# A change to a kernel

A Trainium2 kernel in raw Bass. Each change is traced through the code before it is run; then its result is given, and at the end why.

## The inputs

The reference program's inputs, by name, type and shape:

~~~text
x: float32 [16, 128, 512]
ctx_2048: float32 [16, 128, 512]
mask_BxS2_ik0: int32 [16, 128]
mask_Bx1xSxS2_ff0: float32 [16, 1, 128, 128]
L0_xattn_Wg: float32 [64, 128]
L0_xattn_bg: float32 [64]
L0_xattn_Wtheta: float32 [64, 128]
L0_xattn_btheta: float32 [64]
L0_xattn_Wphi: float32 [64, 128]
L0_xattn_bphi: float32 [64]
L0_xattn_Wz: float32 [128, 64]
L0_xattn_bz: float32 [128]
L0_xattn_gamma: float32 [128]
L0_xattn_beta: float32 [128]
L1_xattn_q_w: float32 [512, 512]
L1_xattn_q_b: float32 [512]
L1_xattn_kv_w: float32 [512, 1024]
L1_xattn_kv_b: float32 [1024]
L1_xattn_out_w: float32 [512, 512]
L1_xattn_out_b: float32 [512]
L1_xattn_postnorm_w: float32 [512]
L1_xattn_mlp_w1: float32 [512, 2048]
L1_xattn_mlp_b1: float32 [2048]
L1_xattn_mlp_w2: float32 [2048, 512]
L1_xattn_mlp_b2: float32 [512]
L2_xattn_ln1_w: float32 [512]
L2_xattn_ln1_b: float32 [512]
L2_xattn_ln2_w: float32 [512]
L2_xattn_ln2_b: float32 [512]
L2_xattn_maa_x: float32 [512]
L2_xattn_maa_w1: float32 [512, 160]
L2_xattn_maa_w2: float32 [5, 32, 512]
L2_xattn_maa_stack: float32 [1, 5, 512]
L2_xattn_time_decay: float32 [512]
L2_xattn_td_w1: float32 [512, 64]
L2_xattn_td_w2: float32 [64, 512]
L2_xattn_u: float32 [32, 16, 1]
L2_xattn_Wr: float32 [512, 512]
L2_xattn_Wk: float32 [512, 512]
L2_xattn_Wv: float32 [512, 512]
L2_xattn_Wg: float32 [512, 512]
L2_xattn_Wo: float32 [512, 512]
L2_xattn_gn_w: float32 [512]
L2_xattn_gn_b: float32 [512]
L2_xattn_ffn_maa_k: float32 [512]
L2_xattn_ffn_maa_r: float32 [512]
L2_xattn_Wfk: float32 [512, 512]
L2_xattn_Wfr: float32 [512, 512]
L2_xattn_Wfv: float32 [512, 512]
L3_xattn_Wq: float32 [512, 512]
L3_xattn_bq: float32 [512]
L3_xattn_Wk: float32 [512, 128]
L3_xattn_bk: float32 [128]
L3_xattn_Wv: float32 [512, 128]
L3_xattn_bv: float32 [128]
L3_xattn_Wo: float32 [512, 512]
L3_xattn_bo: float32 [512]
L3_xattn_gamma: float32 [512]
L3_xattn_beta: float32 [512]
~~~

## The kernel

This version passes the check below. Parts that the changes do not touch are left out, as marked.

~~~python
from contextlib import ExitStack
import concourse.bass as bass
from concourse import mybir
F32 = mybir.dt.float32
F32R = mybir.dt.float32r
I32 = mybir.dt.int32
ALU = mybir.AluOpType
ACT = mybir.ActivationFunctionType
AX = mybir.AxisListType
B = 16
P = 128
D = 512
# ... lines 13 to 30 left out
class Ring:
    def __init__(self, ready, free, banks, per_batch):
        self.ready, self.free, self.banks, self.per_batch = ready, free, banks, per_batch
# ... lines 34 to 40 left out
    def written(self, i, k):
        return i * self.per_batch + k
# ... lines 43 to 64 left out
        self.ready, self.free, self.bank, self.front, self.loop = ready, free, bank, front, loop
# ... lines 66 to 71 left out
        self.ready, self.free, self.bank = lane.ready, lane.free, lane.bank
        self.claim, self.made, self.read = before + 1, before + 1, before + 2
def layer0(nc, a, PS, sem, C, cols, rows, rows1, ident, hsum, halfs, s_const, s_ident, bn, load_x1, load_ctx1, l0_out,
           weights1, s_w1):
    stats, mv, bnt, s_bnv = bn
    with ExitStack() as ctx:
# ... lines 78 to 84 left out
        thetaT = sb("theta", [P, D])
# ... lines 86 to 104 left out
        S = {k: (sem(f"l0_{k}_psum_ready"), sem(f"l0_{k}_psum_free")) for k in rings}
        def ring(k):
            return Ring(*S[k], *rings[k])
        with nc.Block() as block:
            @block.sync
            def _(sp):
                G = ring("g")
# ... lines 112 to 126 left out
                with sp.Fori(1, B) as i:
                    sp.wait_ge(G.ready, G.written(i - 1, 1))
# ... lines 129 to 140 left out
                for w, name in zip(weights1, ("q_w", "k_w", "v_w", "out_w", "mlp_w1", "mlp_w2")):
                    for piece in range(w.shape[1] * w.shape[2] // (NC * D)):
                        k += 1
                        pool.wait_ge(s_in, 32 * (k + 1))
                        part = (slice(None), slice(None), slice(piece * D, (piece + 1) * D)) if w.shape[1] == NC else \
                            (slice(None), slice(piece * NC, (piece + 1) * NC))
                        pool.dma_start(w[part], a[name][part]).then_inc(s_w1, 16)
                pool.wait_ge(s_hsum, 48)
                pool.wait_ge(s_w1, 16 * k)
            @block.tensor
            def _(pe):
                for k in rings:
                    pe.sem_inc(S[k][1], len(rings[k][0]))
                pe.sem_inc(s_store, 16)
                TP, G, F, T, U, O = (ring(k) for k in ("tp", "g", "f", "t", "u", "o"))
                pe.wait_ge(s_w0, 80)
                pe.wait_ge(s_ident, 3)
                def theta_phi(i):
                    TP.begin(i)
                    pe.wait_ge(s_in, 32 * i + 32)
                    for n, x in ((0, xin), (1, cin)):
                        b = TP.next()
                        pe.wait_ge(TP.free, TP.count)
                        nc.tensor.matmul(PS[b][:, :], w0[:, n * P:(n + 1) * P], x[:, :], start=True, stop=True)\
                            .then_inc(TP.ready, 1)
                def g_proj(i):
                    G.begin(i)
                    b = G.next()
                    pe.wait_ge(G.free, G.count)
                    for j in range(NC):
                        mm = nc.tensor.matmul(PS[b][:, j * CI:(j + 1) * CI], xin[:, j * P:(j + 1) * P], w0[:, 2 * P:2 * P + CI],
                                              start=True, stop=True)
                    mm.then_inc(G.ready, 1)
                def scores(i, chunks):
                    if 0 in chunks:
                        F.begin(i)
                        pe.wait_ge(TP.free, TP.read(i, 2))
                    for n, c in enumerate(chunks):
                        b = F.next()
                        pe.wait_ge(F.free, F.count)
                        half = slice(n * HALF, (n + 1) * HALF)
                        nc.tensor.matmul(PS[b][:, :], phiT[half, c * P:(c + 1) * P], thetaT[half, :], start=True, stop=True)\
                            .then_inc(F.ready, 1)
                def turn_probs(i, chunks):
                    if 0 in chunks:
                        T.begin(i)
                        U.begin(i)
                    for c in chunks:
                        r = (T, U)[c % 2]
                        b = r.next()
                        pe.wait_ge(r.free, r.count)
                        pe.wait_ge(s_norm, NC * i + c + 1)
                        for j in range(NC):
                            mm = nc.tensor.transpose(PS[b][:, j * P:(j + 1) * P], probs[:, c, j * P:(j + 1) * P], ident[:, :])
                        mm.then_inc(r.ready, 1)
                def out_y(i):
                    O.begin(i)
                    b = O.next()
                    pe.wait_ge(O.free, O.count)
                    pe.wait_ge(G.free, G.read(i, 1))
                    pe.wait_ge(T.free, T.read(i, 2))
                    pe.wait_ge(U.free, U.read(i, 2))
                    for j in range(NC // 2):
                        for n in range(2):
                            k = n * NC // 2 + j
                            mm = nc.tensor.matmul(PS[b][n * HALF:(n + 1) * HALF, :], g[:, k, :], probsT[:, k, :],
                                                  start=(j == 0), stop=(j == NC // 2 - 1))
                    mm.then_inc(O.ready, 1)
                def out_z(i):
                    b = O.next()
                    pe.wait_ge(O.free, O.count)
                    pe.wait_ge(O.free, O.read(i, 1))
                    nc.tensor.matmul(PS[b][:, :], wz[:, :], y[:, :], start=True, stop=True).then_inc(O.ready, 1)
                theta_phi(0)
                g_proj(0)
                scores(0, (0, 1))
                scores(0, (2, 3))
                theta_phi(1)
                g_proj(1)
                with pe.Fori(1, B - 1) as i:
# ... lines 221 to 229 stand in the diff
                scores(B - 1, (0, 1))
                turn_probs(B - 2, (2, 3))
                out_y(B - 2)
                scores(B - 1, (2, 3))
                out_z(B - 2)
                turn_probs(B - 1, (0, 1))
                turn_probs(B - 1, (2, 3))
                out_y(B - 1)
                out_z(B - 1)
            @block.scalar
            def _(act):
                TP, G, F, U, O = (ring(k) for k in ("tp", "g", "f", "u", "o"))
                act.wait_ge(s_const, 48)
                def theta(i):
                    TP.begin(i)
                    b = TP.next()
                    act.wait_ge(TP.ready, TP.count)
                    nc.scalar.activation(thetaT[:, :], PS[b][:, :], ACT.Identity, bias=bias2[:, 0:1]).then_inc(TP.free, 1)
                def phi(i):
                    b = TP.next()
# ... lines 250 to 255 stand in the diff
                    nc.scalar.activation(g[:, :, :], PS[b][:, 0:NC * CI].rearrange("p (j o) -> p j o", j=NC), ACT.Copy)\
                        .then_inc(G.free, 1)
                def exp(i, c):
                    if c == 0:
                        F.begin(i)
                    b = F.next()
                    act.wait_ge(s_nmax, NC * i + c + 1)
                    nc.scalar.activation(probs[:, c, :], PS[b][:, :], ACT.Exp, bias=nmax[:, c:c + 1],
                                         accum_out=rsum[:, c:c + 1]).then_inc(F.free, 1)
                def copy_probsT3(i):
                    U.begin(i)
                    U.next()
                    b = U.next()
                    act.wait_ge(U.ready, U.count)
                    nc.scalar.activation(probsT[:, :, 3 * P:NC * P], PS[b][:, :].rearrange("p (j i) -> p j i", j=NC), ACT.Copy)\
                        .then_inc(U.free, 1)
                def copy_y(i):
                    O.begin(i)
                    b = O.next()
                    act.wait_ge(O.ready, O.count)
                    nc.scalar.activation(y[:, :], PS[b][:, :], ACT.Identity, bias=C("bg")).then_inc(O.free, 1)
                def copy_z(i):
                    b = O.next()
                    act.wait_ge(O.ready, O.count)
                    act.wait_ge(s_store, 16 * i + 16)
                    if not isinstance(i, int) or i > 0:
                        act.wait_ge(s_stat, i)
                    nc.scalar.activation(wy[:, :], PS[b][:, :], ACT.Identity, bias=C("bz")).then_inc(O.free, 1)
                    act.wait_ge(O.free, O.read(i, 2))
                    act.dma_start(l0_out[i], wy[:, :]).then_inc(s_store, 16)
                theta(0)
                phi(0)
                copy_g(0)
                exp(0, 0)
                exp(0, 1)
                exp(0, 2)
                exp(0, 3)
                theta(1)
                phi(1)
                def batch(i, last=False):
# ... lines 296 to 303 stand in the diff
                    exp(i, 2)
                    exp(i, 3)
                    copy_z(i - 1)
                batch(1)
                with act.Fori(2, B - 1) as i:
                    batch(i)
                batch(B - 1, True)
                copy_probsT3(B - 1)
                copy_y(B - 1)
                copy_z(B - 1)
                act.wait_ge(s_store, 16 * (B + 1))
            @block.vector
            def _(dve):
                F, T, U, O = ring("f"), ring("t"), ring("u"), ring("o")
                def maximum(i, c):
                    if c == 0:
                        F.begin(i)
                    b = F.next()
                    dve.wait_ge(F.ready, F.count)
                    nc.vector.tensor_reduce(nmax[:, c:c + 1], PS[b][:, :], AX.X, ALU.max, negate=True)\
                        .then_inc(s_nmax, 1)
                def normalise(i, c):
                    dve.wait_ge(F.free, F.read(i, c + 1))
                    nc.vector.reciprocal(rinv[:, c:c + 1], rsum[:, c:c + 1]).then_inc(s_rinv, 1)
                    dve.wait_ge(s_rinv, NC * i + c + 1)
                    nc.vector.tensor_scalar(probs[:, c, :], probs[:, c, :], rinv[:, c:c + 1], None, ALU.mult)\
                        .then_inc(s_norm, 1)
                def copy_probsT(i, c):
                    r = (T, U)[c % 2]
                    if c < 2:
                        r.begin(i)
                    b = r.next()
                    dve.wait_ge(r.ready, r.count)
                    nc.vector.tensor_copy(probsT[:, :, c * P:(c + 1) * P],
                                          PS[b][:, :].rearrange("p (j i) -> p j i", j=NC)).then_inc(r.free, 1)
                def statistics(i):
                    dve.wait_ge(O.free, O.read(i, 2))
                    nc.vector.bn_stats(stats[:, i, :], wy[:, :]).then_inc(s_stat, 1)
                for c in range(NC):
                    maximum(0, c)
                for c in range(NC):
                    normalise(0, c)
                def batch(i, first=False):
                    copy_probsT(i - 1, 0)
                    copy_probsT(i - 1, 1)
                    maximum(i, 0)
                    maximum(i, 1)
                    copy_probsT(i - 1, 2)
                    normalise(i, 0)
                    normalise(i, 1)
                    if not first:
                        statistics(i - 2)
                    maximum(i, 2)
                    maximum(i, 3)
                    normalise(i, 2)
                    normalise(i, 3)
                batch(1, True)
                with dve.Fori(2, B) as i:
                    batch(i)
                copy_probsT(B - 1, 0)
                copy_probsT(B - 1, 1)
                copy_probsT(B - 1, 2)
                statistics(B - 2)
                statistics(B - 1)
                dve.wait_ge(s_stat, B)
def layer1(nc, a, PS, sem, C, R, cols_of, ident, halfs, bn_scale, bn_shift, bn, inputs, load_x, load_ctx, loaded, l1_out,
           weights, early, s_early, s_w2, norm, norm_sems):
    stats, mv, bnt, s_bnv = bn
    wyin, xin, maski, hT = inputs
    s_in, s_ctx, s_mask = loaded
    q_w, k_w, v_w, out_w, mlp_w1, mlp_w2 = weights
    x2, row12, st62, mv2, ve2, rstd2, nx2, xaT2, sx2, z2 = norm
    s_x, s_var1, s_rstd1, s_nx1, s_first1, s_z, s_wvm, s_wv, s_dveN, s_stored1 = norm_sems
    NK = 2
    NG = H1 // 2
    HQ = P // D1
    NB = P // D1
    HH = H1 // 2
    MOVES = 16 * NB * NK
    def pair(g):
        return [8 * (g // HQ) + g % HQ, 8 * (g // HQ) + HQ + g % HQ]
    with ExitStack() as ctx:
# ... lines 386 to 436 left out
        S = {k: (sem(f"l1_{k}_psum_ready"), sem(f"l1_{k}_psum_free")) for k in rings}
# ... lines 438 to 441 left out
        def slot(i, name):
            if isinstance(i, int) and i == 0:
                return next(u for u in A.values() if name in u.front).at_front(name)
            u = next(u for u in A.values() if name in u.loop)
            return u.at_loop(i, name, BEHIND[u.bank] if isinstance(i, int) and i == B else 0)
        def latents_slot(i):
            if isinstance(i, int) and i == 0:
# ... lines 449 to 452 left out
        with nc.Block() as block:
            @block.sync
            def _(sp):
                def move_probs(i):
                    O.begin(i)
                    if not isinstance(i, int) or i > 0:
                        sp.wait_ge(O.ready, O.written(i - 1, 1))
# ... lines 460 to 473 left out
                O = ring("o")
# ... lines 475 to 502 left out
            def _(pool):
                O = ring("o")
# ... lines 505 to 508 left out
                def latents_b2(i):
                    pool.wait_ge(s_lat, i + 1)
                    if not isinstance(i, int) or i > 0:
                        pool.wait_ge(s_latb2, i)
                    nc.gpsimd.tensor_tensor(latb2n[:, :], lat[:, :], R("b2"), ALU.add).then_inc(s_latb2n, 1)
                def latents_out_b(i):
                    if not isinstance(i, int) or i > 0:
# ... lines 516 to 520 left out
                def next_latents_b2(i):
                    pool.wait_ge(s_latb2n, i + 1)
                    if not isinstance(i, int) or i > 0:
# ... lines 524 to 552 left out
            def _(pe):
                for k in rings:
                    pe.sem_inc(S[k][1], len(rings[k][0]))
                for u in A.values():
                    pe.sem_inc(u.free, 1)
                SR, O = (ring(k) for k in "so")
# ... lines 559 to 590 left out
                def values(i, n):
                    if isinstance(i, int) and i == 0 and n == 0:
                        pe.wait_ge(s_ctx, 16)
                    u = slot(i, f"v{n}")
                    ps = claim(u)
                    for c in range(NC):
                        mm = nc.tensor.matmul(ps[:, :], hT[:, c, n * P:(n + 1) * P], v_w[:, c, :],
                                              start=(c == 0), stop=(c == NC - 1))
                    mm.then_inc(u.ready, 1)
# ... lines 600 to 610 left out
                            rows = slice(D1 * q, D1 * q + D1)
                            mm = nc.tensor.matmul(PS[q][:, e * 256:(e + 1) * 256], qT[rows, c, :], kT[rows, c, :],
                                                  start=True, stop=True)
                            if e == 1:
                                mm.then_inc(SR.ready, 1)
                def attend(i):
                    O.begin(i)
                    b = O.next()
                    pe.wait_ge(O.free, O.count)
                    for half in range(2):
                        pe.wait_ge(s_probsT, MOVES * (2 * i + half + 1))
                        pe.sem_inc(s_hold1, 1)
                        for c in (2 * half, 2 * half + 1):
                            for n in range(NK):
                                for q in range(HQ):
                                    h = HQ * c + q
                                    mm = nc.tensor.matmul(PS[b][D1 * q:D1 * (q + 1), c * P:(c + 1) * P], v[:, n, h, :],
                                                          probsT[:, n, :, h, :], start=(n == 0), stop=(n == NK - 1))
                    mm.then_inc(O.ready, 1)
                def project(i):
                    b = O.next()
                    pe.wait_ge(O.free, O.count)
                    pe.wait_ge(s_attnT, i + 1)
                    for c in range(NC):
                        mm = nc.tensor.matmul(PS[b][:, :], attnT[:, c, :], out_w[:, c, :], start=(c == 0), stop=(c == NC - 1))
                    mm.then_inc(O.ready, 1)
                def turn_normed(i):
                    u = slot(i + 1, "tn")
                    ps = claim(u)
                    pe.wait_ge(s_an, i + 1)
                    for c in range(NC):
                        mm = nc.tensor.transpose(ps[:, c * P:(c + 1) * P], an[:, c * P:(c + 1) * P], ident[:, :])
                    mm.then_inc(u.ready, 1)
                def hidden(i, j):
                    if j == 0:
                        copied(slot(i + 1, "tn"))
                    u = slot(i + 1, f"h{j}")
                    ps = claim(u)
                    for f in range(4):
                        m = 4 * j + f
                        for c in range(NC):
                            mm = nc.tensor.matmul(ps[:, f * P:(f + 1) * P], mlp_w1[:, c, m * P:(m + 1) * P],
                                                  nT[:, c, :], start=(c == 0), stop=(c == NC - 1))
                    mm.then_inc(u.ready, 1)
                def mlp_out(i, j):
                    u = slot(i + 1, "out")
                    if j == 0:
                        claim(u)
                    copied(slot(i + 1, f"h{j}"))
                    for f in range(4 * j, 4 * j + 4):
                        mm = nc.tensor.matmul(PS[u.bank][:, :], gT[:, f, :], mlp_w2[:, f, :], start=(f == 0), stop=(f == NF - 1))
                    if j == 3:
                        mm.then_inc(u.ready, 1)
                def batch(i, first=False, last=False):
                    queries(i)
                    if first:
                        keys(i, 0)
                        keys(i, 1)
                    attend(i - 1)
                    if not first:
                        keys(i, 0)
                    project(i - 1)
                    if not first:
                        keys(i, 1)
                    values(i, 0)
                    turn_normed(i - 1)
                    values(i, 1)
                    scores(i, 0)
                    hidden(i - 1, 0)
                    scores(i, 1)
                    for j in range(1, 4):
                        hidden(i - 1, j)
                    for j in range(3):
                        mlp_out(i - 1, j)
                    if not last:
                        turn_latents(i + 1)
                    mlp_out(i - 1, 3)
                values(0, 0)
                turn_latents(0)
                queries(0)
# ... lines 691 to 698 stand in the diff
                    batch(i)
                batch(B - 1, last=True)
                attend(B - 1)
                project(B - 1)
                turn_normed(B - 1)
                for j in range(4):
                    hidden(B - 1, j)
                pe.wait_ge(s_nx1, 1)
                pe.wait_ge(SR.free, SR.read(B - 1, NG))
                for c in range(NC):
                    mm = nc.tensor.transpose(PS[0][:, c * P:(c + 1) * P], nx2[:, c * P:(c + 1) * P], ident[:, :])
                mm.then_inc(s_turn2, 1)
                for j in range(4):
                    mlp_out(B - 1, j)
            @block.scalar
            def _(act):
                SR, O = (ring(k) for k in "so")
                act.wait_ge(s_ones, 1)
                def batch_norm(i, first=False):
                    act.wait_ge(s_in, 32 * i + 32)
                    if first:
                        act.wait_ge(s_bnv, 6)
                    else:
                        act.wait_ge(s_latb2n, i)
                        act.wait_ge(s_latb, i)
                    nc.scalar.activation(lat[:, :], wyin[:, :], ACT.Identity, bias=bn_shift[:, :], scale=bn_scale[:, :])\
                        .then_inc(s_bn, 1)
                def made(u):
                    act.wait_ge(u.ready, u.made)
                    return PS[u.bank]
                def copy_latents(i):
                    u = latents_slot(i)
                    ps = made(u)
                    nc.scalar.activation(hT[:, :, P:2 * P], ps[:, :].rearrange("p (c t) -> p c t", c=NC), ACT.Copy).then_inc(u.free, 1)
                def copy_q(i):
                    u = slot(i, "q")
                    ps = made(u)
                    for c in range(NC):
                        ac = nc.scalar.activation(qT[:, c, :], ps[:, c * P:(c + 1) * P], ACT.Identity, bias=C("q_b", c))
                    ac.then_inc(u.free, 1)
                def copy_k(i, half):
                    u = slot(i, f"k{half}")
                    ps = made(u)
                    for e in range(2):
                        c = 2 * half + e
                        ac = nc.scalar.activation(kT[:, c, :], ps[:, e * 256:(e + 1) * 256], ACT.Identity, bias=C("k_b", c))
                    ac.then_inc(u.free, 1)
                def copy_v(i, n):
                    u = slot(i, f"v{n}")
                    ps = made(u)
                    nc.scalar.activation(v[:, n, :, :], ps[:, :].rearrange("p (h d) -> p h d", h=H1), ACT.Copy).then_inc(u.free, 1)
                def gelu(i, j):
                    u = slot(i + 1, f"h{j}")
                    ps = made(u)
                    for f in range(4):
                        ac = nc.scalar.activation(gT[:, 4 * j + f, :], ps[:, f * P:(f + 1) * P], ACT.Gelu_apprx_tanh,
                                                  bias=C("b1", 4 * j + f))
                    ac.then_inc(u.free, 1)
                def exps(i, g):
                    act.wait_ge(SR.free, SR.read(i, g + 1))
                    for h in pair(g):
                        ac = nc.scalar.activation(probs[:, h, :], probs[:, h, :], ACT.Exp, bias=nmax[:, h:h + 1],
                                                  scale=-1.0, accum_out=rsum[:, h:h + 1])
                    ac.then_inc(s_exp, 1)
                def squares(i):
                    act.wait_ge(O.free, O.read(i, 2))
                    nc.scalar.activation(sq[:, :], ao[:, :], ACT.Square, accum_out=ss[:, :]).then_inc(s_ss, 1)
                def store(i):
                    u = slot(i + 1, "out")
                    act.wait_ge(u.free, u.read)
                    act.dma_start(l1_out[i], xo[:, :]).then_inc(s_store, 16)
                def batch(i, last=False):
                    copy_q(i)
                    copy_k(i, 0)
                    squares(i - 1)
                    copy_k(i, 1)
                    for n in range(NK):
                        copy_v(i, n)
                    if not last:
                        batch_norm(i + 1)
                    for g in range(4):
                        exps(i, g)
                    gelu(i - 1, 0)
                    for j in range(2):
                        exps(i, 4 + 2 * j)
                        exps(i, 5 + 2 * j)
                        gelu(i - 1, 1 + j)
                    gelu(i - 1, 3)
                    if not last:
                        copy_latents(i + 1)
                    store(i - 1)
                batch_norm(0, True)
                copy_v(0, 0)
                copy_latents(0)
                copy_q(0)
                copy_k(0, 0)
                copy_k(0, 1)
                batch_norm(1)
# ... lines 797 to 805 stand in the diff
                squares(B - 1)
                for j in range(4):
                    gelu(B - 1, j)
                act.wait_ge(s_turn2, 1)
                for c in range(NC):
                    ac = nc.scalar.activation(xaT2[:, c, 1:P + 1], PS[0][:, c * P:(c + 1) * P], ACT.Identity,
                                              bias=C("ln1_b", c), scale=C("ln1_w", c))
                ac.then_inc(s_xa2, 1)
                store(B - 1)
            @block.vector
            def _(dve):
                SR, O = (ring(k) for k in "so")
                dve.wait_ge(s_ones, 1)
                def batch_norm_factors():
                    nc.vector.bn_aggr(mv[:, :], stats[:, :, :].rearrange("p b s -> p (b s)")).then_inc(s_bnv, 1)
                    dve.wait_ge(s_bnv, 1)
                    nc.vector.tensor_scalar(bnt[:, 0:1], mv[:, 1:2], 1e-5, None, ALU.add).then_inc(s_bnv, 1)
                    dve.wait_ge(s_bnv, 3)
                    nc.vector.tensor_scalar(bn_scale[:, :], bnt[:, 1:2], C("bn_gamma"), None, ALU.mult).then_inc(s_bnv, 1)
                    dve.wait_ge(s_bnv, 4)
                    nc.vector.tensor_scalar(bn_shift[:, :], mv[:, 0:1], bn_scale[:, :], -1.0, ALU.mult, ALU.mult)\
                        .then_inc(s_bnv, 1)
                    dve.wait_ge(s_bnv, 5)
                    nc.vector.tensor_scalar(bn_shift[:, :], bn_shift[:, :], C("bn_beta"), None, ALU.add).then_inc(s_bnv, 1)
                def mask(i):
                    dve.wait_ge(s_mask, 16 * i + 16)
                    nc.vector.tensor_scalar(negm[:, 0:P], maski[:, :], 0.0, -NEG, ALU.is_equal, ALU.mult)\
                        .then_inc(s_negm, 1)
                    dve.wait_ge(s_negm, i + 1)
                def maxima(i, g):
                    b = SR.next()
                    dve.wait_ge(SR.ready, SR.count)
                    dve.sem_inc(s_hold, 1)
                    for e, h in enumerate(pair(g)):
                        mx = nc.vector.tensor_tensor_reduce(probs[:, h, :], PS[b][:, e * 256:(e + 1) * 256], negm[:, :],
                                                            -1.0 / D1, 3.0e38, ALU.add, ALU.min, nmax[:, h:h + 1])
                    mx.then_inc(SR.free, 1)
                def normalise(i, half):
                    dve.wait_ge(s_exp, NG * i + 4 * half + 4)
                    r = slice(HH * half, HH * half + HH)
                    nc.vector.reciprocal(rinv[:, r], rsum[:, r]).then_inc(s_rinv, 1)
                    dve.wait_ge(s_rinv, 2 * i + half + 1)
                    for k in range(HH * half, HH * half + HH, 2):
                        nc.vector.tensor_tensor(probs[:, k:k + 2, :], probs[:, k:k + 2, :],
                                                rinv[:, k:k + 2].unsqueeze(2).to_broadcast([P, 2, NK * P]), ALU.mult).then_inc(s_norm, 1)
                def turn_probs(i, half):
                    n = 2 * i + half
                    if not isinstance(n, int) or n > 0:
                        dve.wait_ge(s_probsT, MOVES * n)
                    dve.wait_ge(s_norm, HH // 2 * (n + 1))
                    dve.sem_inc(s_hold, 1)
                    blocks = probs[:, HH * half:HH * half + HH, :].rearrange("p h (n m j) -> p n m h j", n=NK, j=D1)
                    for m in range(NB):
                        nc.vector.transpose(turned[:, :, m, :, :], blocks[:, :, m, :, :]).then_inc(s_turned, 1)
                def attention(i):
                    O.begin(i)
                    b = O.next()
                    dve.wait_ge(O.ready, O.count)
                    nc.vector.tensor_tensor(attnT[:, :, :], PS[b][:, :].rearrange("p (c t) -> p c t", c=NC),
                                            cols_of("v_b").unsqueeze(2).to_broadcast([P, NC, P]), ALU.add).then_inc(O.free, 1)
                    dve.wait_ge(O.free, O.read(i, 1))
                    dve.sem_inc(s_attnT, 1)
                def residual(i):
                    b = O.next()
                    dve.wait_ge(O.ready, O.count)
                    dve.wait_ge(s_latb, i + 1)
                    nc.vector.tensor_tensor(ao[:, :], PS[b][:, :], latb[:, :], ALU.add).then_inc(O.free, 1)
                def rms_norm(i):
                    dve.wait_ge(s_ss, i + 1)
                    nc.vector.tensor_scalar(ms[:, :], ss[:, :], 1.0 / D, 1e-6, ALU.mult, ALU.add).then_inc(s_ms, 1)
                    dve.wait_ge(s_rstd, i + 1)
                    nc.vector.tensor_scalar(an[:, :], ao[:, :], rstd[:, :], None, ALU.mult).then_inc(s_an, 1)
                def copy_normed(i):
                    u = slot(i + 1, "tn")
                    dve.wait_ge(u.ready, u.made)
                    nc.vector.tensor_tensor(nT[:, :, :], PS[u.bank][:, :].rearrange("p (c t) -> p c t", c=NC),
                                            cols_of("post_w").unsqueeze(2).to_broadcast([P, NC, P]), ALU.mult)\
                        .then_inc(u.free, 1)
                def output(i):
                    u = slot(i + 1, "out")
# ... lines 886 to 951 left out
        self.ready, self.free = bank.ready, bank.free
        self.before = bank.base_free + bank.n_free
# ... lines 954 to 958 left out
def latest(uses):
# ... lines 960 to 963 left out
    return last.values()
class Bank:
    def __init__(self, ready, free):
        self.ready, self.free = ready, free
# ... lines 968 to 976 left out
def layers23(nc, a, PS, quad, sem, C, R, CS, col_at, ident, hsum, halfs, l1_out, early, s_early, shared, s_w2,
# ... lines 978 to 989 left out
    with ExitStack() as ctx:
# ... lines 991 to 1120 left out
        S = {k: (sem(f"l23_{k}_psum_ready"), sem(f"l23_{k}_psum_free")) for k in ("quad", 5, 6, 7)}
# ... lines 1122 to 1155 left out
        def steps(eng, name_of, segments):
# ... lines 1157 to 1172 left out
            for k, b in banks.items():
                b.enter_loop([r for bank, r in USES.values() if bank == k])
            for i in range(last, B - 1):
                for b in banks.values():
                    b.turn(i - last)
                step(i, *(i - k for k in range(1, last + 1)))
            for b in banks.values():
# ... lines 1180 to 1187 left out
        def later(i):
            return not isinstance(i, int) or i > 0
        with nc.Block() as block:
            @block.sync
            def _(sp):
# ... lines 1193 to 1199 left out
                def n_ldx(i, uses):
                    if isinstance(i, int) and i == B - 1:
# ... lines 1202 to 1351 left out
            def _(pe):
                def after_first():
                    pass
                def claim(u):
                    if not isinstance(u.before, int) or u.before > 0:
# ... lines 1357 to 1382 left out
                def p_t5(i, uses):
                    u, b = uses[("p_t5",)], BANK["p_t5"]
                    if isinstance(i, int) and i == 0:
# ... lines 1386 to 1430 left out
                def p_k(i, uses):
                    if isinstance(i, int) and i == 0:
# ... lines 1433 to 1438 left out
                def p_v(i, uses):
                    if isinstance(i, int) and i == 0:
# ... lines 1441 to 1443 left out
                def p_g(i, uses):
                    if isinstance(i, int) and i == 0:
# ... lines 1446 to 1527 left out
                def w_out(i, uses):
                    if isinstance(i, int) and i == 0:
# ... lines 1530 to 1547 left out
                def a_q(i, uses):
                    t = uses[("a_x",)]
                    if isinstance(i, int) and i == 0:
# ... lines 1551 to 1553 left out
                def a_kv(i, uses):
                    u, b = uses[("a_kv",)], BANK["a_kv"]
                    if isinstance(i, int) and i == 0:
# ... lines 1557 to 1600 left out
            def _(act):
# ... lines 1602 to 1636 left out
                def p_u1(i, uses):
                    if isinstance(i, int) and i == 0:
# ... lines 1639 to 1648 left out
                def p_k(i, uses):
                    if isinstance(i, int) and i == 0:
# ... lines 1651 to 1686 left out
                def w_rstd(i, uses):
                    u = uses[("w_rstd",)]
                    act.wait_ge(u.free, u.done)
                    if isinstance(i, int) and i == 0:
# ... lines 1691 to 2158 left out
~~~

## The check

Each version is built for the chip and then run in the instruction-level simulator with its race detector on. The run must end, and the outputs must be finite and agree with the reference within bounds. A version can fail by a data race, a semaphore race, a deadlock, NaN or inf, wrong values, a read of memory that it has not written, or a refusal by the build. The simulator fills memory that was never written with NaN and refuses most reads of bytes that still belong to an earlier tile.

## Change 1, to the kernel above

~~~diff
--- before.py
+++ after.py
@@ -221,9 +221,9 @@
                     turn_probs(i - 1, (0, 1))
                     scores(i, (0, 1))
                     turn_probs(i - 1, (2, 3))
+                    theta_phi(i + 1)
                     out_y(i - 1)
                     scores(i, (2, 3))
-                    theta_phi(i + 1)
                     g_proj(i + 1)
                     out_z(i - 1)
                 turn_probs(B - 2, (0, 1))
@@ -250,6 +250,8 @@
                     act.wait_ge(TP.ready, TP.count)
                     nc.scalar.activation(phiT[:, :], PS[b][:, :], ACT.Identity, bias=bias2[:, 1:2]).then_inc(TP.free, 1)
                 def copy_g(i):
+                    if not isinstance(i, int) or i > 0:
+                        act.wait_ge(O.ready, O.written(i - 1, 1))
                     G.begin(i)
                     b = G.next()
                     act.wait_ge(G.ready, G.count)
@@ -296,8 +298,8 @@
                     exp(i, 0)
                     copy_probsT3(i - 1)
                     exp(i, 1)
+                    copy_g(i)
                     copy_y(i - 1)
-                    copy_g(i)
                     if not last:
                         theta(i + 1)
                         phi(i + 1)
@@ -691,8 +693,8 @@
                 keys(0, 0)
                 keys(0, 1)
                 scores(0, 0)
+                values(0, 1)
                 scores(0, 1)
-                values(0, 1)
                 turn_latents(1)
                 batch(1, first=True)
                 with pe.Fori(2, B - 1) as i:
@@ -797,9 +799,9 @@
                 for g in range(4):
                     exps(0, g)
                 copy_v(0, 1)
+                copy_latents(1)
                 for g in range(4, NG):
                     exps(0, g)
-                copy_latents(1)
                 with act.Fori(1, B - 1) as i:
                     batch(i)
                 batch(B - 1, last=True)
~~~

### Trace

1. The hunks in order:
   - Layer 0, PE loop: `theta_phi(i + 1)` moves from after `scores(i, (2, 3))` to before `out_y(i - 1)`. It touches the TP banks, xin, cin and, through ACT, thetaT and phiT.
   - Layer 0, ACT: `copy_g` gains a wait on `O.ready` at `O.written(i - 1, 1)`.
   - Layer 0, ACT `batch`: `copy_g(i)` moves ahead of `copy_y(i - 1)`. It touches g and the G and O semaphores.
   - Layer 1, PE front: `values(0, 1)` moves ahead of `scores(0, 1)`. It touches hT, v_w and an A bank.
   - Layer 1, ACT front: `copy_latents(1)` moves ahead of `exps(0, 4..)`. It touches hT columns P:2P.

2. Does the moved `theta_phi` get its inputs? At i=1 it runs for batch 2. It waits `s_in` at 32*2+32 = 96, so load 2 must have landed. The sync loop holds load 2 for `G.ready` at `G.written(1, 1)`, and `g_proj(1)` was issued before the loop. At i=7 it needs load 8, gated by `g_proj(7)` of trip 6. At i=14 it needs load 15, gated by `g_proj(14)` of trip 13. Its `TP.free` wait needs theta(i) and phi(i), which ACT runs one batch earlier. No cycle appears here.

3. Who reads thetaT and phiT after the moved call? `scores` reads `phiT[half, c * P:(c + 1) * P], thetaT[half, :]`. For chunks 2 and 3 of batch i it is now issued after `theta_phi(i + 1)`. The ACT writers are `nc.scalar.activation(thetaT[:, :], ...)` and `nc.scalar.activation(phiT[:, :], ...)`, each gated only by `act.wait_ge(TP.ready, TP.count)`. thetaT is one buffer, `sb("theta", [P, D])`, and both tensors are addressed with no batch index.

4. The old order supplied the protection. TP.ready for batch i+1 was incremented by a matmul behind `scores(i, (2, 3))`, and the Trainium skill's TensorE page says matmuls start and complete in program order. In the new order that increment comes ahead of those scores, so TP.ready says nothing about them.

5. Does another ACT wait order theta(i+1) behind the late scores? Trip i=1 on ACT:
   - exp(1,0) and exp(1,1) wait s_nmax at 5 and 6, which cover chunks 0 and 1 only.
   - copy_probsT3(0) waits U.ready, from turn_probs(0,(2,3)), ahead of the late scores.
   - copy_g(1) waits G.ready from `g_proj(1)`, ahead of the loop, and O.ready from out_y(0).
   - copy_y(0) waits O.ready from out_y(0), also ahead of the late scores.
   - theta(2) then waits TP.ready, raised before out_y(0).

   The first wait that covers chunk 2 is exp(1,2) at s_nmax 7, and it sits after theta(2) and phi(2). Nothing orders the writes behind the reads.

6. Could the PE side order them the other way? `scores(i, (2, 3))` waits only `F.free`. The wait `TP.free` at `TP.read(i, 2)` stands under `if 0 in chunks` and concerns batch i. So theta(2) may write thetaT while scores(1, (2,3)) reads it. The same holds at i=7 and at i=14, where theta(15) meets scores(14, (2,3)). After out_y(0) completes, PE goes to chunk 2 while ACT does copy_g(1), copy_y(0) and then theta(2). Even if the scores usually win on time, no semaphore makes it so.

7. Does the copy_g move hurt g? out_y(i-1) reads `g[:, k, :]`, and copy_g(i) now waits O.ready at (i-1)*per_batch+1, the first O use of batch i-1, which is out_y(i-1). Its mm carries the increment, so the overwrite of g is ordered. out_y(i-1) needs the O bank free, copy_g(i-1), and the T and U copies, copy_probsT3(i-1) among them, and ACT has issued its own share earlier. For i=0 the guard skips the wait. At B-1 the needed out_y(B-2) follows turn_probs(B-2,(2,3)), and nothing in it needs copy_g(B-1). This hunk holds.

8. Layer 1 front: values(0,1) reads hT columns P:2P, and turn_latents(1) still follows it on PE. copy_latents(1) waits for that turn's ready count, so hT is overwritten only after values(0,1) is done. copy_v(0,1) still precedes copy_latents(1) on ACT.

9. Can the earlier copy_latents(1) stall? It needs scores(0,1) to issue, which needs SR banks freed by `maxima` on DVE. `maxima` waits on SR.ready. A normalise(0,0) ahead of it would need s_exp at 4, met by exps 0..3. The DVE front order and the slot tables are left out, so this stays open but shows no visible cycle. It also comes after layer 0.

10. Weighing: the unordered ACT overwrite of thetaT and phiT against PE reads in scores(i,(2,3)) recurs on every loop trip and is met first at i=1 of layer 0. Wrong values could follow if the write wins, but the detector should report the pair regardless of timing. The forecast is a data race.

Verdict before the run: it fails with a data race (chance of passing: 3 in 100).

### Result

The version failed with a data race.

~~~text
RaceCondition: Single-core race (core 0)
WRITE(theta) without proper synchronization with prior op READ(theta) which is PE instruction #41, but this WRITE is only synchronized with PE instructions through #40.
Prior Instruction I-250 :  PE Matmult wait:S[l0_f_psum_free]>=R[PE_tmp_247] out=[dt.float32@quad_set:[[2048, 128], [1, 512]]] in=[dt.float32@theta_set:[[512, 64], [1, 512]], dt.float32@phi_set+256:[[512, 64], [1, 128]]] start_tensor_calc=True stop_tensor_calc=True tile_size=(64, 128) tile_position=(0, 0)  update:S[l0_f_psum_ready]++1
Current Instruction I-379 : ACT Activation wait:S[l0_tp_psum_ready]>=5 out=[dt.float32@theta_set:[[512, 128], [1, 512]]] in=[dt.float32@bank4_set:[[512, 128], [1, 512]], dt.float32@theta_phi_bias_set:[[2, 128], [1, 1]], 1, 0] func=ActivationFunctionType.Identity  update:S[l0_tp_psum_free]++1
~~~

## Trying a fix

Steps 3 to 5 found this. The message's WRITE is ACT's I-379, theta(2), waiting l0_tp_psum_ready>=5; the READ is PE #41, I-250, in scores, while ACT is synchronized only through PE #40. A repair must make theta wait for all of the previous batch's scores; phi follows it on ACT.

~~~diff
--- before.py
+++ after.py
@@ -242,4 +242,6 @@
                 act.wait_ge(s_const, 48)
                 def theta(i):
+                    if not isinstance(i, int) or i > 0:
+                        act.wait_ge(F.ready, F.written(i - 1, NC))
                     TP.begin(i)
                     b = TP.next()
~~~

F.ready at F.written(i - 1, NC) covers all four score matmuls, so both overwrites follow their reads. The scores still need only exps that ACT issued earlier, likely with two F banks, so no cycle arises. The next F.ready increment needs TP.free from phi(i), hence follows this wait. The ring's left-out table is likely four per batch. The reordered layer 1 front remains the main hidden risk, though its printed order looks sound. Chance of passing: 88 in 100.

The patched version passed the check.

The run confirms that waiting on all four score matmuls of the previous batch removes the race without a deadlock; the patched version was not run on a chip. The patch cures the fault. It gives up an overlap: `theta(i + 1)` still waits for `scores(i, (2, 3))`, since `thetaT` is one buffer. At `theta(1)` the wait adds nothing, because `exp(0, 3)` already follows the last maximum. The forecast's two F banks were a guess at left-out lines. The ring table that gives `per_batch` is left out too, though the printed `scores` calls raise `F.ready` four times a batch.

## Why change 1 failed

The deciding rule, from the Trainium skill's architecture page: engines run in parallel and are ordered only by semaphores. Before the change, `theta_phi(i + 1)` stood behind `scores(i, (2, 3))` on PE, so the `TP.ready` increment that ACT waited for came after the late reads. A chip would be exposed too, because the overwrite can meet the reads; how often is not run.

The trace in hindsight. The forecast was right. Steps 3 to 5 decided it, and the message bears them out. Step 2 rested on left-out load lines when it tied each load to a trip. Step 6 guessed at timing ("usually win on time"), which no run shows. Step 9 left a possible layer 1 stall open; the patched version keeps that reorder and ends, so under the simulator it does not stall. The same pass agrees with steps 7 and 8.

To carry over. When a producer matmul is moved ahead of other matmuls whose operands its consumer engine overwrites, check that some wait on the consumer still covers those later reads; the ready count no longer does.
